# A change to a kernel

A Trainium2 kernel in Tile for eight cores. Each change is traced through the code before it is run; then its result is given, and at the end why.

## The inputs

From the reference program:

~~~python
kernel_name = 'mk_sandwich_d1_jaxref_r4_b49a8e'
~~~

The reference program's inputs, by name, type and shape, before any split over the cores:

~~~text
L0_attn_input_tensor: bfloat16 [8, 1024, 256]
L0_attn_Wx: bfloat16 [512, 256]
L0_attn_Wz: bfloat16 [512, 256]
L0_attn_conv_w: bfloat16 [512, 1, 4]
L0_attn_conv_b: bfloat16 [512]
L0_attn_Wb: bfloat16 [512, 512]
L0_attn_Wc: bfloat16 [512, 512]
L0_attn_Wdt: bfloat16 [8, 512]
L0_attn_b_dt: bfloat16 [8]
L0_attn_log_a: bfloat16 [8]
L0_attn_d_param: bfloat16 [8]
L0_attn_gn_w: bfloat16 [512]
L0_attn_gn_b: bfloat16 [512]
L0_attn_Wout: bfloat16 [256, 512]
L0_ffn_w1: bfloat16 [1024, 256]
L0_ffn_b1: bfloat16 [1024]
L0_ffn_w2: bfloat16 [256, 1024]
L0_ffn_b2: bfloat16 [256]
~~~

## The kernel

This version passes the check below.

~~~python
import ml_dtypes
import numpy as np
import concourse.bass as bass
from concourse import mybir
from concourse.libnrt import PhysicalAddress, logical_to_physical_core_id
from concourse.replica_groups import get_dma_mask_from_physical
AF = mybir.ActivationFunctionType
OP = mybir.AluOpType
BF = mybir.dt.bfloat16
F32 = mybir.dt.float32
EPS = 1e-5
P = 128
def input_shard_spec():
    return {"L0_attn_input_tensor": (("core_a", "core_b", "hbm"), None, None)}
def _bc(ap, n):
    return ap.unsqueeze(len(ap.shape)).to_broadcast([*ap.shape, n])
def kernel(tc, ins, outs):
    nc = tc.nc
    out = outs[0]
    pe, dve, act, pool = nc.tensor, nc.vector, nc.scalar, nc.gpsimd
    x_in = ins["L0_attn_input_tensor"]
    Wx, Wz, Wb, Wc = (ins["L0_attn_" + n] for n in ("Wx", "Wz", "Wb", "Wc"))
    Wdt, Wout = ins["L0_attn_Wdt"], ins["L0_attn_Wout"]
    w1, w2 = ins["L0_ffn_w1"], ins["L0_ffn_w2"]
    xt = x_in[0].rearrange("(t p) d -> p t d", p=P)
    ii = np.arange(P)
    bf = ml_dtypes.bfloat16
    cf32 = np.zeros((P, 4, P), np.float32)
    cf32[:, 0] = ii[:, None] <= ii[None, :]
    cf32[:, 1] = ii[:, None] > ii[None, :]
    cf32[:, 2] = np.eye(P)
    cf32[:, 3] = (ii[:, None] // 64 == ii[None, :] // 64) / 64.0
    d_cf32 = nc.inline_tensor(cf32, name="c_f32")
    d_ident = nc.inline_tensor(np.eye(P).astype(bf), name="c_ident")
    cen = (np.eye(256) - 1.0 / 256).reshape(2, P, 256).transpose(1, 0, 2)
    d_cen = nc.inline_tensor(np.ascontiguousarray(cen).astype(bf), name="c_cen")
    rr = np.zeros((47, 4, 8, P), np.float32)
    for hp in range(4):
        rr[hp:12:4, hp] = 1.0
    for i in range(32):
        rr[15 + i, :, :, i::32] = 1.0
    d_rhs = nc.inline_tensor(rr.reshape(47, 4096).astype(bf), name="c_rhs")
    ll = np.ones((35, 8, 4, P), np.float32)
    for i in range(32):
        for b in range(4):
            ll[3 + i, :, b] = np.where(ii > 32 * b + i, -30000.0, 0.0)
    d_lhs = nc.inline_tensor(ll.reshape(35, 4096).astype(bf), name="c_lhs")
    with (
        tc.sbuf_pool(name="const", bufs=1) as cp,
        tc.sbuf_pool(name="work", bufs=2) as wp,
        tc.psum_pool(name="psA", bufs=4) as psA,
        tc.psum_pool(name="psY", bufs=2) as psY,
        tc.psum_pool(name="psS", bufs=2) as psS,
        tc.tile_pool(name="dram", bufs=1, space=bass.MemoryType.DRAM) as dp,
    ):
        def st(shape, dt, name):
            return cp.tile(shape, dt, name=name)
        def after(a, b):
            tc.add_manual_dep(a.ins, b.ins.name, mybir.DependencyInfo(mybir.DependencyClass.NoSync, mybir.DependencyReason.DATA), reason="order")
            return a
        ET = mybir.EngineType
        ssd_cm = tc.sbuf_pool(name="ssd", bufs=1)
        sp = ssd_cm.__enter__()
        x = st([P, 8, 256], BF, "x")
        ident = st([P, P], BF, "ident")
        cen = st([P, 2, 256], BF, "cen")
        cf = st([P, 4, P], F32, "cf")
        cw = st([P, 4, 4], BF, "cw")
        cb = st([P, 4], BF, "cb")
        wdt_n = st([8, 512], BF, "wdt_n")
        won = st([P, 2, 512], BF, "won")
        dpar = st([P, 4], BF, "dpar")
        loga = st([P, 8], BF, "loga")
        bdt = st([P, 8], BF, "bdt")
        gnw = st([P, 4], BF, "gnw")
        gnb = st([P, 4], BF, "gnb")
        b1 = st([P, 8], BF, "b1")
        b2 = st([P, 256], BF, "b2")
        w2n = st([P, 2, 1024], BF, "w2n")
        for q in range(4):
            (nc.scalar if q % 2 else nc.sync).dma_start(out=x[:, 2 * q:2 * q + 2, :], in_=xt[:, 2 * q:2 * q + 2, :])
        nc.gpsimd.dma_start(out=ident[:], in_=d_ident[:, :])
        lnt = nc.scalar.preload_act_table_set("natural_log_exp_and_others")
        nc.gpsimd.dma_start(out=cw[:], in_=ins["L0_attn_conv_w"][:, :, :].rearrange("(c p) o k -> p c (o k)", p=P))
        nc.gpsimd.dma_start(out=cb[:], in_=ins["L0_attn_conv_b"][:].rearrange("(c p) -> p c", p=P))
        for hh in range(2):
            nc.gpsimd.dma_start(out=dpar[hh * 64:(hh + 1) * 64, :], in_=ins["L0_attn_d_param"][:].rearrange("(a b) -> b a", b=2)[hh:hh + 1, :].to_broadcast([64, 4]))
        nc.gpsimd.dma_start(out=wdt_n[:], in_=Wdt[:, :])
        def load_T(w, rows, cols, name, eng):
            t = st([P, cols // P, rows], BF, name)
            for k in range(cols // P):
                eng.dma_start_transpose(out=t[:, k, :], in_=w[:, k * P:(k + 1) * P])
            return t
        wxT = load_T(Wx, 512, 256, "wxT", nc.sync)
        wzT = load_T(Wz, 512, 256, "wzT", nc.sync)
        rhsD = sp.tile([P, 4, 8, P], BF, name="rhsD")
        lhsD = sp.tile([P, 8, 4, P], BF, name="lhsD")
        nc.sync.dma_start(out=cf[:], in_=d_cf32[:, :, :])
        nc.sync.dma_start(out=bdt[:], in_=ins["L0_attn_b_dt"][:].unsqueeze(0).to_broadcast([P, 8]))
        nc.sync.dma_start(out=loga[:], in_=ins["L0_attn_log_a"][:].unsqueeze(0).to_broadcast([P, 8]))
        wbT = load_T(Wb, 512, 512, "wbT", nc.sync)
        wcT = load_T(Wc, 512, 512, "wcT", nc.sync)
        w1T = load_T(w1, 1024, 256, "w1T", nc.sync)
        tri, ups, idf, blk = (cf[:, i, :] for i in range(4))
        zt = st([P, 512], BF, "zt")
        dve.memset(zt[:], 0.0)
        xp = st([P, 4, 1028], BF, "xp")
        dve.memset(xp[:, :, 0:4], 0.0)
        mhalf = st([P, 8], F32, "mhalf")
        pool.memset(mhalf[:], -0.5)
        ones_bf = st([P, P], BF, "ones_bf")
        onesf = st([P, P], F32, "onesf")
        def warm(n):
            psw = psS.tile([P, 512], F32, name="pss")
            for i in range(n):
                pe.matmul(psw[:], lhsT=zt[:, 0:P], rhs=zt[:], start=True, stop=True)
        warm(10)
        def rstd(o, v, s=1.0):
            if s == 1.0:
                pool.tensor_scalar(out=o, in0=v, scalar1=EPS, scalar2=None, op0=OP.add)
            else:
                pool.tensor_scalar(out=o, in0=v, scalar1=s, scalar2=EPS, op0=OP.mult, op1=OP.add)
            return pool.tensor_tensor(out=o, in0=o, in1=mhalf[:, 0:o.shape[-1]], op=OP.pow)
        def ln_stats(src, mv):
            bst = wp.tile([P, 6], F32, name="bst", bufs=4)
            dve.bn_stats(out=bst[:], in_=src)
            dve.bn_aggr(out=mv, in_=bst[:])
        xnT = st([P, 2, 1024], BF, "xnT")
        mv1 = st([P, 8, 2], F32, "mv1")
        rs1 = st([P, 8], F32, "rs1")
        xn = st([P, 8, 256], BF, "xn")
        cwf = st([P, 16], F32, "cwf")
        cbf = st([P, 4], F32, "cbf")
        dpf = st([P, 4], F32, "dpf")
        dg = st([P, 8, P], BF, "dg")
        dgd = st([P, 4, P], BF, "dgd")
        epst = st([P, 1], F32, "epst")
        dve.memset(epst[:], EPS)
        def ln1_stats(q):
            q2 = slice(2 * q, 2 * q + 2)
            bst = [wp.tile([P, 6], F32, name="bst", bufs=4) for _ in range(2)]
            for i in range(2):
                dve.bn_stats(out=bst[i][:], in_=x[:, 2 * q + i, :])
            for i in range(2):
                dve.bn_aggr(out=mv1[:, 2 * q + i, :], in_=bst[i][:])
            act.activation(out=rs1[:, q2], in_=mv1[:, q2, 1], func=AF.Ln, bias=epst[:])
            return act.activation(out=rs1[:, q2], in_=rs1[:, q2], func=AF.Exp, scale=-0.5)
        def ln1_apply(q):
            ps = psY.tile([P, 2, 256], BF, name="psy")
            for t in (2 * q, 2 * q + 1):
                a = dve.tensor_scalar(out=xn[:, t, :], in0=x[:, t, :], scalar1=mv1[:, t, 0:1], scalar2=rs1[:, t:t + 1], op0=OP.subtract, op1=OP.mult)
                for k in range(2):
                    pe.transpose(ps[:, k, (t % 2) * P:(t % 2 + 1) * P], xn[:, t, k * P:(k + 1) * P], ident[:])
            return a, act.copy(out=xnT[:, :, q * 256:(q + 1) * 256], in_=ps[:])
        with tc.manual_schedule(engines={ET.Activation, ET.DVE}):
            ln1_stats(0)
            ln1_stats(1)
            ln1_apply(0)
            warm(3)
            ln1_apply(1)
            warm(3)
            ln1_stats(2)
            ln1_stats(3)
            ln1_apply(2)
            xnl, xnc = ln1_apply(3)
        pool.tensor_copy(cwf[:], cw[:].rearrange("p a b -> p (a b)"))
        pool.tensor_copy(cbf[:], cb[:])
        for i in range(8):
            pool.tensor_scalar(out=dg[:, i, :], in0=ident[:], scalar1=cwf[:, i:i + 1], scalar2=None, op0=OP.mult)
        pool.memset(ones_bf[:], 1.0)
        pool.memset(onesf[:], 1.0)
        inv_p = st([P, P], BF, "inv_p")
        pool.memset(inv_p[:], 1.0 / P)
        sz = st([P, 4, 1024], BF, "sz")
        xc = st([P, 4, 1024], BF, "xc")
        def proj(wT, src, kk, m, n):
            ps = psA.tile([P, 512], F32, name="psa")
            for k in range(kk):
                pe.matmul(ps[:], lhsT=wT[:, k, m * P:(m + 1) * P], rhs=src[:, k, n * 512:(n + 1) * 512], start=k == 0, stop=k == kk - 1)
            return ps
        def conv_pe(m, n):
            ps = psA.tile([P, 512], F32, name="psa")
            for j in range(4):
                pe.matmul(ps[:], lhsT=dg[:, m * 4 + j, :], rhs=xp[:, m, 1 + j + n * 512:1 + j + (n + 1) * 512], start=j == 0, stop=j == 3)
            act.activation(out=xc[:, m, n * 512:(n + 1) * 512], in_=ps[:], func=AF.Silu, bias=cbf[:, m:m + 1])
        cvl = None
        def conv_dve(m, n):
            nonlocal cvl
            acc = wp.tile([P, 512], F32, name="cacc", bufs=4)
            for j in range(4):
                src = xp[:, m, 1 + j + n * 512:1 + j + (n + 1) * 512]
                w = cwf[:, m * 4 + j:m * 4 + j + 1]
                if j == 0:
                    dve.tensor_scalar(out=acc[:], in0=src, scalar1=w, scalar2=None, op0=OP.mult)
                else:
                    cvl = dve.scalar_tensor_tensor(out=acc[:], in0=src, scalar=w, in1=acc[:], op0=OP.mult, op1=OP.add)
            return act.activation(out=xc[:, m, n * 512:(n + 1) * 512], in_=acc[:], func=AF.Silu, bias=cbf[:, m:m + 1])
        for n in range(2):
            for m in (2, 3, 0, 1):
                ps = proj(wxT, xnT, 2, m, n)
                o = (act.copy if m < 2 or n else dve.tensor_copy)(out=xp[:, m, 4 + n * 512:4 + (n + 1) * 512], in_=ps[:])
                after(o, xnc if m < 2 or n else xnl)
                xpl = o
        after(nc.scalar.preload_act_table_set("silu_and_others"), xpl)
        for n in range(2):
            for m in range(2 - n):
                conv_pe(m, n)
            for m in (2, 3, 1)[:2 + n]:
                last = conv_dve(m, n)
        pool.tensor_copy(dpf[:], dpar[:])
        for i in range(4):
            dgl = pool.tensor_scalar(out=dgd[:, i, :], in0=ident[:], scalar1=dpf[:, i:i + 1], scalar2=None, op0=OP.mult)
        late = []
        for hh in range(2):
            late.append(nc.gpsimd.dma_start(out=rhsD[hh * 64:hh * 64 + 47, :, :, :].rearrange("p h c i -> p (h c i)"), in_=d_rhs[:, :]))
            late.append(nc.gpsimd.dma_start(out=lhsD[hh * 64 + 12:hh * 64 + 47, :, :, :].rearrange("p c b j -> p (c b j)"), in_=d_lhs[:, :]))
        late.append(nc.gpsimd.dma_start(out=w2n[:], in_=w2[:, :].rearrange("(t p) k -> p t k", p=P)))
        late.append(nc.gpsimd.dma_start(out=cen[:], in_=d_cen[:, :, :]))
        late.append(nc.gpsimd.dma_start(out=won[:], in_=Wout[:, :].rearrange("(t p) k -> p t k", p=P)))
        late.append(nc.gpsimd.dma_start(out=gnw[:], in_=ins["L0_attn_gn_w"][:].rearrange("(c p) -> p c", p=P)))
        late.append(nc.gpsimd.dma_start(out=gnb[:], in_=ins["L0_attn_gn_b"][:].rearrange("(c p) -> p c", p=P)))
        late.append(nc.gpsimd.dma_start(out=b1[:], in_=ins["L0_ffn_b1"][:].rearrange("(c p) -> p c", p=P)))
        late.append(nc.gpsimd.dma_start(out=b2[:], in_=ins["L0_ffn_b2"][:].unsqueeze(0).to_broadcast([P, 256])))
        for d in late:
            after(d, dgl)
        for n in range(2):
            for m in range(4):
                ps = proj(wzT, xnT, 2, m, n)
                zl = act.activation(out=sz[:, m, n * 512:(n + 1) * 512], in_=ps[:], func=AF.Silu)
        xtk = sp.tile([P, 8, 512], BF, name="xtk")
        bw = sp.tile([P, 8, 512], BF, name="bw")
        def tok_major(dst, src, m):
            nc.sync.dma_start_transpose(out=dst[:, :, m * P:(m + 1) * P], in_=src[:, m, :])
        for m in range(4):
            tok_major(xtk, xc, m)
        wdtT = st([P, 4, 8], BF, "wdtT")
        pst = psS.tile([P, 4, 8], BF, name="pss")
        for k in range(4):
            pe.transpose(pst[:, k, :], wdt_n[:, k * P:(k + 1) * P], ident[0:8, 0:8])
        after(dve.tensor_copy(wdtT[:], pst[:]), cvl)
        bT = st([P, 4, 1024], BF, "bT")
        cT = st([P, 4, 1024], BF, "cT")
        def b_unit(m, n, e):
            ps = proj(wbT, xc, 4, m, n)
            return (act.copy if e is act else e.tensor_copy)(out=bT[:, m, n * 512:(n + 1) * 512], in_=ps[:])
        b_unit(0, 0, act)
        for m in (1, 2):
            after(b_unit(m, 0, dve), cvl)
        psd = psS.tile([P, 64], F32, name="pss")
        for c in range(8):
            for k in range(4):
                pe.matmul(psd[:, c * 8:(c + 1) * 8], lhsT=xc[:, k, c * P:(c + 1) * P], rhs=wdtT[:, k, :], start=k == 0, stop=k == 3)
        w1s = st([P, 2, 1024], BF, "w1s")
        w2s = st([P, 8, 256], BF, "w2s")
        woc = st([P, 4, 256], BF, "woc")
        al2 = st([P, 2], F32, "al2")
        cm = st([P, 2, 256], BF, "cm")
        def wprep(i):
            if i < 4:
                k = i // 2
                if i % 2 == 0:
                    act.activation(out=w1s[:, k, :], in_=w1T[:, k, :], func=AF.Sign)
                else:
                    return dve.tensor_tensor(out=w1T[:, k, :], in0=w1T[:, k, :], in1=w1s[:, k, :], op=OP.mult)
            elif i < 6:
                k = i - 4
                act.activation(out=w2s[:, 4 * k:4 * k + 4, :].rearrange("p a b -> p (a b)"), in_=w2n[:, k, :], func=AF.Abs, accum_out=al2[:, k:k + 1])
            else:
                k = i - 6
                act.activation(out=w2n[:, k, :], in_=w2n[:, k, :], func=AF.Sign)
        dt_order = tc.manual_schedule(engines={ET.DVE, ET.Activation})
        dt_order.__enter__()
        lnx = after(nc.scalar.preload_act_table_set("natural_log_exp_and_others"), last)
        after(lnx, zl)
        dtr = st([P, 2, 4, 8], F32, "dtr")
        for b in range(2):
            dve.tensor_tensor(out=dtr[:, b].rearrange("p a c -> p c a"), in0=psd[:].rearrange("p (c a b) -> p c a b", b=2, a=4)[:, :, :, b],
                              in1=bdt[:].rearrange("p (a b) -> p a b", b=2)[:, :, b].unsqueeze(1).to_broadcast([P, 8, 4]), op=OP.add)
        dts = st([P, 64], F32, "dts")
        dtf = dtr[:].rearrange("p b a c -> p (b a c)")
        sab = st([P, 64], F32, "sab")
        dve.scalar_tensor_tensor(out=sab[:], in0=dtf, scalar=-1.0, in1=dtf, op0=OP.mult, op1=OP.min)
        after(act.activation(out=sab[:], in_=sab[:], func=AF.Exp), lnx)
        act.activation(out=sab[:], in_=sab[:], func=AF.Ln, bias=1.0)
        dve.scalar_tensor_tensor(out=dts[:], in0=dtf, scalar=0.0, in1=sab[:], op0=OP.max, op1=OP.add)
        ea = st([P, 2, 4], F32, "ea")
        fe = act.activation(out=ea[:], in_=loga[:].rearrange("p (a b) -> p b a", b=2), func=AF.Exp)
        after(fe, lnx)
        dA = st([P, 2, 64], F32, "dA")
        ldt = st([P, 64], F32, "ldt")
        dve.tensor_scalar(out=ldt[:], in0=dts[:], scalar1=1e-30, scalar2=None, op0=OP.max)
        act.activation(out=ldt[:], in_=ldt[:], func=AF.Ln)
        for s in range(2):
            dve.scalar_tensor_tensor(out=dA[:, s].rearrange("p (h c) -> p h c", c=8), in0=dts[:].rearrange("p (h c) -> p h c", c=8), scalar=(-1.0, 1.0)[s],
                                     in1=_bc(ea[:].rearrange("p a b -> p (a b)"), 8), op0=OP.mult, op1=OP.mult)
        b_unit(3, 0, dve)
        b_unit(0, 1, dve)
        wprep(4)
        wprep(5)
        psc = psS.tile([P, 4, P], F32, name="pss")
        pe.matmul(psc[0:64, 0, :], lhsT=dA[:, 0], rhs=tri, start=True, stop=True)
        pe.matmul(psc[0:64, 1, :], lhsT=dA[:, 1], rhs=tri, start=True, stop=False)
        pe.matmul(psc[0:64, 1, :], lhsT=ldt[:], rhs=idf, start=False, stop=True)
        pe.matmul(psc[:, 2, 0:64], lhsT=ups, rhs=dA[:, 0], start=True, stop=False)
        pe.matmul(psc[:, 2, 0:64], lhsT=idf, rhs=ldt[:], start=False, stop=True)
        pe.matmul(psc[:, 3, 0:64], lhsT=onesf[:], rhs=dA[:, 0], start=True, stop=True)
        ecum = st([64, P], BF, "ecum")
        act.activation(out=ecum[:], in_=psc[0:64, 0, :], func=AF.Exp)
        b_unit(1, 1, act)
        wprep(0)
        b_unit(2, 1, act)
        b_unit(3, 1, act)
        wprep(2)
        escr = dp.tile([2, 4096], BF, name="escr")
        E = st([P, 4, 1024], BF, "E")
        spl = st([64, 3, P], BF, "spl")
        spn = st([64, 3, 4, P], BF, "spn")
        rem = st([64, 2, P], F32, "rem")
        def split(o, v, rm):
            n = o.shape[2] if len(o.shape) == 4 else 0
            w = (lambda a: a.unsqueeze(1).to_broadcast([64, n, P])) if n else (lambda a: a)
            f = (lambda r: o[:, r, 0]) if n else (lambda r: o[:, r])
            dve.tensor_copy(o[:, 0], w(v))
            dve.tensor_tensor(out=rm, in0=v, in1=f(0), op=OP.subtract)
            dve.tensor_copy(o[:, 1], w(rm))
            dve.tensor_tensor(out=rm, in0=rm, in1=f(1), op=OP.subtract)
            return dve.tensor_copy(o[:, 2], w(rm))
        split(spl[:], psc[0:64, 0, :], rem[:, 0])
        spe = split(spn[:], psc[0:64, 1, :], rem[:, 1])
        tok_major(bw, bT, 0)
        nc.sync.dma_start(out=escr[:].rearrange("b (h i) -> (b h) i", i=P), in_=ecum[:])
        wdec = st([P, 2, 4, 8], F32, "wdec")
        act.activation(out=wdec[:].rearrange("p b a c -> p (b a c)"), in_=psc[:, 2, 0:64], func=AF.Exp)
        cdec = st([P, 2, 4, 8], F32, "cdec")
        act.activation(out=cdec[:].rearrange("p b a c -> p (b a c)"), in_=psc[:, 3, 0:64], func=AF.Exp)
        rhs2 = rhsD[:].rearrange("(a q) h c i -> q a (h c i)", a=2)
        for r in range(3):
            nc.gpsimd.dma_start(out=rhs2[12 + r], in_=spl[:, r, :])
        for m in (1, 2):
            tok_major(bw, bT, m)
        for hh in range(2):
            for r in range(3):
                (nc.sync if hh else nc.gpsimd).dma_start(out=lhsD[hh * 64 + 4 * r:hh * 64 + 4 * r + 4, :, :, :].rearrange("p c b j -> p c (b j)"), in_=spn[hh * 32:(hh + 1) * 32, r, :, :].rearrange("p b j -> p (b j)"))
        tok_major(bw, bT, 3)
        for n in range(2):
            for hh in range(2):
                nc.sync.dma_start(out=E[hh * 64:(hh + 1) * 64, :, n * 512:(n + 1) * 512], in_=escr[hh:hh + 1, :].rearrange("o (a t) -> o a t", a=4)[:, :, n * 512:(n + 1) * 512].to_broadcast([64, 4, 512]))
        cdh = st([P, 4, 8], F32, "cdh")
        for hh in range(2):
            pool.tensor_copy(cdh[hh * 64:(hh + 1) * 64, :, :], cdec[hh * 64:(hh + 1) * 64, hh, :, :])
        dt_order.__exit__(None, None, None)
        def centre_wo():
            for j in range(2):
                ps = psA.tile([P, 2, 256], F32, name="psa")
                for i in range(2):
                    k = 2 * j + i
                    for d in range(2):
                        pe.matmul(ps[:, i, :], lhsT=won[:, d, k * P:(k + 1) * P], rhs=cen[:, d, :], start=d == 0, stop=d == 1)
                wop.append(ps)
        wop = []
        def woc_out(j, e):
            (dve.tensor_copy if e is dve else act.copy)(out=woc[:, 2 * j:2 * j + 2, :], in_=wop[j][:])
        ct = E
        def b_weight(c, e, behind=None):
            for b in range(2):
                v = bw[:, c, :].rearrange("p (a b q) -> p a b q", b=2, q=64)[:, :, b]
                o = e.tensor_tensor(out=v, in0=v, in1=_bc(wdec[:, b, :, c], 64), op=OP.mult)
                if behind is not None:
                    after(o, behind)
            return o
        def ct_part(m, n, e):
            ns = slice(n * 512, (n + 1) * 512)
            return e.tensor_tensor(out=ct[:, m, ns], in0=cT[:, m, ns], in1=E[:, m, ns], op=OP.mult)
        y = xp[:, :, 4:1028]
        ysz = st([P, 4, 1024], BF, "ysz")
        yst = st([P, 3, 4, 6], F32, "yst")
        ys3 = st([P, 2, 4], F32, "ys3")
        def decay(c):
            if c > 7:
                return None
            pd = [psA.tile([P, 4, P], F32, name="psa") for g in range(2)]
            for g in range(2):
                for b in range(4):
                    for j in range(2):
                        hs, js = slice(g * 64, g * 64 + 47), slice(j * 64, (j + 1) * 64)
                        pe.matmul(pd[g][js, :, 32 * b:32 * b + 32], lhsT=lhsD[hs, c, b, js], rhs=rhsD[hs, :, c, 32 * b:32 * b + 32], start=True, stop=True)
            ls = []
            for g in range(2):
                l = wp.tile([P, 4, P], BF, name="L", bufs=6)
                act.activation(out=l[:], in_=pd[g][:], func=AF.Exp)
                ls.append(l)
            return ls
        def scores(c):
            if c > 7:
                return None
            cs = slice(c * P, (c + 1) * P)
            ps = [psA.tile([P, 4, P], F32, name="psa") for g in range(2)]
            for g in range(2):
                for hp in range(4):
                    for j in range(2):
                        hs, js = slice(g * 64, (g + 1) * 64), slice(c * P + j * 64, c * P + (j + 1) * 64)
                        pe.matmul(ps[g][j * 64:(j + 1) * 64, hp, :], lhsT=bT[hs, hp, js], rhs=cT[hs, hp, cs], start=True, stop=True)
            return ps
        def masked(ps, ls):
            if ps is None:
                return None
            Ms = []
            for g in range(2):
                m = wp.tile([P, 4, P], BF, name="M", bufs=4)
                dve.tensor_tensor(out=m[:], in0=ps[g][:], in1=ls[g][:], op=OP.mult)
                Ms.append(m)
            return Ms
        def state_in(c):
            if c > 6:
                return None
            pss = psS.tile([P, 4, 64], F32, name="pss")
            for hp in range(4):
                for hh in range(2):
                    hq = slice(hp * P + hh * 64, hp * P + (hh + 1) * 64)
                    pe.matmul(pss[hh * 64:(hh + 1) * 64, hp, :], lhsT=bw[:, c, hq], rhs=xtk[:, c, hq], start=True, stop=True)
            return pss
        b1f = st([P, 8], F32, "b1f")
        b2s = st([P, 1], F32, "b2s")
        b2c = st([P, 256], BF, "b2c")
        pool.tensor_copy(b1f[:], b1[:])
        order = tc.manual_schedule(engines={ET.PE, ET.DVE, ET.Activation})
        order.__enter__()
        def al_ops():
            dve.tensor_reduce(out=b2s[:], in_=b2[:], op=OP.add, axis=mybir.AxisListType.X)
            dve.tensor_scalar(out=b2s[:], in0=b2s[:], scalar1=1.0 / 256, scalar2=None, op0=OP.mult)
            dve.tensor_scalar(out=b2c[:], in0=b2[:], scalar1=b2s[:], scalar2=None, op0=OP.subtract)
            for k in range(2):
                dve.tensor_scalar(out=al2[:, k:k + 1], in0=al2[:, k:k + 1], scalar1=1.0 / 1024, scalar2=None, op0=OP.mult)
            for k in range(2):
                dve.tensor_scalar(out=cm[:, k, :], in0=cen[:, k, :], scalar1=al2[:, k:k + 1], scalar2=None, op0=OP.mult)
        Ls = {}
        for i in range(8):
            m, n = i % 4, i // 4
            ps = proj(wcT, xc, 4, m, n)
            (dve.tensor_copy if n == 0 and m % 2 else act.copy)(out=cT[:, m, n * 512:(n + 1) * 512], in_=ps[:])
            if i == 0:
                wprep(6)
                after(wprep(1), spe)
            elif i == 1:
                wprep(7)
                wprep(3)
            elif i == 2:
                al_ops()
            elif i == 3:
                L0 = decay(0)
            elif i == 4:
                ps0 = scores(0)
                b_weight(0, pool)
                bl = b_weight(1, pool)
                ctl = after(ct_part(0, 0, pool), bl)
                b_weight(2, pool, ctl)
                M = masked(ps0, L0)
            elif i == 5:
                Ls[1] = decay(1)
                for m in range(1, 4):
                    ct_part(m, 0, dve)
            elif i == 6:
                psn = scores(1)
                ct_part(0, 1, dve)
                ct_part(1, 1, dve)
            elif i == 7:
                Ls[2] = decay(2)
        S = None
        def gate_y(t, behind):
            ts = slice(t * P, (t + 1) * P)
            after(pool.tensor_tensor(out=ysz[:, :, ts], in0=y[:, :, ts], in1=sz[:, :, ts], op=OP.mult), behind)
        for c in range(8):
            cs = slice(c * P, (c + 1) * P)
            pss = state_in(c)
            Mn = masked(psn, Ls.get(c + 1))
            if c < 7:
                Sn = wp.tile([P, 4, 64], BF, name="Sn", bufs=3)
                if S is None:
                    dve.tensor_copy(Sn[:], pss[:])
                else:
                    tmp = wp.tile([P, 4, 64], F32, name="stmp")
                    stl = pool.tensor_tensor(out=tmp[:], in0=S[:], in1=_bc(cdh[:, :, c], 64), op=OP.mult)
                    after(stl, ctl)
                    dve.tensor_tensor(out=Sn[:], in0=tmp[:], in1=pss[:], op=OP.add)
                if c == 6:
                    for t in range(2):
                        gate_y(t, stl)
            if c == 0:
                ct_part(2, 1, dve)
                ct_part(3, 1, dve)
            if c == 7:
                warm(3)
            if 0 < c < 5:
                b_weight(c + 2, pool, stl)
            psy = psY.tile([P, 4, P], F32, name="psy")
            ya = [psy[:, hp, :] for hp in range(4)]
            if c == 7:
                ps7 = psS.tile([P, P], F32, name="pss")
                ya[3] = ps7[:]
            for hp in range(4):
                for hh in range(2):
                    hq = slice(hp * P + hh * 64, hp * P + (hh + 1) * 64)
                    pe.matmul(ya[hp][hh * 64:(hh + 1) * 64], lhsT=xtk[:, c, hq], rhs=M[hh][:, hp, :], start=hp == 0 or c == 7 and hp == 3, stop=False)
            for hp in range(4):
                for hh in range(2):
                    hs = slice(hh * 64, (hh + 1) * 64)
                    pe.matmul(ya[hp][hs], lhsT=dgd[hs, hp, hs], rhs=xc[hs, hp, cs], start=False, stop=S is None and hp == 3)
            if S is not None:
                for hp in range(4):
                    for hh in range(2):
                        hs = slice(hh * 64, (hh + 1) * 64)
                        pe.matmul(ya[hp][hs], lhsT=S[hs, hp, :], rhs=ct[hs, hp, cs], start=False, stop=hp == 3 or c == 7 and hp == 2)
            Ls[c + 3], psn = decay(c + 3), scores(c + 2)
            M = Mn
            if c < 7:
                S = Sn
            if c < 7:
                act.copy(out=y[:, :, cs], in_=psy[:])
            bns = {2: [(0, 0), (3, 0)], 3: [(1, 0), (2, 0)], 5: [(0, 1), (1, 1), (3, 1)], 6: [(2, 1)], 7: [(0, 2), (1, 2), (2, 2), (3, 2), (0, 3), (1, 3), (2, 3), (3, 3)]}
            for hp, a in bns.get(c, ()):
                lo, hi = ((0, 256), (256, 640), (640, 896), (896, 1024))[a]
                src = ya[hp] if a == 3 else y[:, hp, lo:hi]
                if hp < 3:
                    dve.bn_stats(out=yst[:, hp, a, :], in_=src)
                else:
                    jk = wp.tile([P, 512], BF, name="jk")
                    act.activation(out=jk[:, 0:hi - lo], in_=src, func=AF.Copy, scale=1.0 / 1024, accum_out=ys3[:, 0, a:a + 1])
                    act.activation(out=jk[:, 0:hi - lo], in_=src, func=AF.Square, scale=1.0 / 32, accum_out=ys3[:, 1, a:a + 1])
        act.copy(out=y[:, 3, cs], in_=ya[3])
        act.copy(out=y[:, 0:3, cs], in_=psy[:, 0:3, :])
        centre_wo()
        woc_out(0, act)
        gmv = st([P, 4, 2], F32, "gmv")
        for hp in range(3):
            dve.bn_aggr(out=gmv[:, hp, :], in_=yst[:, hp, :, :].rearrange("p a b -> p (a b)"))
        dve.tensor_reduce(out=gmv[:, 3, :], in_=ys3[:], op=OP.add, axis=mybir.AxisListType.X)
        gms = st([P, 4], F32, "gms")
        gmq = st([P, 4], F32, "gmq")
        gmg = st([P, 4], F32, "gmg")
        mve = st([P, 8], F32, "mve")
        pool.tensor_scalar(out=mve[:], in0=mv1[:, :, 1], scalar1=EPS, scalar2=None, op0=OP.add)
        dve.tensor_tensor(out=gms[:, 0:3], in0=gmv[:, 0:3, 0], in1=gmv[:, 0:3, 0], op=OP.mult)
        w2p = []
        def w2_scaled(j):
            ps = (psA if j < 2 else psY).tile([P, 2, 256], F32, name="psa" if j < 2 else "psy")
            for i in range(2):
                k = 2 * j + i
                for d in range(2):
                    pe.matmul(ps[:, i, :], lhsT=w2n[:, d, k * P:(k + 1) * P], rhs=cm[:, d, :], start=d == 0, stop=d == 1)
            w2p.append(ps)
        def w2_out(j, e, a=0, b=2):
            (dve.tensor_copy if e is dve else act.copy)(out=w2s[:, 2 * j + a:2 * j + b, :], in_=w2p[j][:, a:b, :])
        w2_scaled(0)
        psg = psS.tile([P, 4, 2], F32, name="pss")
        pe.matmul(psg[:], lhsT=blk, rhs=gmv[:], start=True, stop=False)
        pe.matmul(psg[:, 0:3, 1], lhsT=blk, rhs=gms[:, 0:3], start=False, stop=True)
        act.activation(out=gmq[:], in_=psg[:, :, 0], func=AF.Square)
        woc_out(1, dve)
        w2_out(0, act)
        for j in range(1, 4):
            w2_scaled(j)
        psa1 = psS.tile([P, 8], F32, name="pss")
        for m in range(8):
            for k in range(2):
                pe.matmul(psa1[:, m:m + 1], lhsT=w1T[:, k, m * P:(m + 1) * P], rhs=ones_bf[:, 0:1], start=k == 0, stop=k == 1)
        gvar = st([P, 4], F32, "gvar")
        dve.tensor_tensor(out=gvar[:], in0=psg[:, :, 1], in1=gmq[:], op=OP.subtract)
        dve.tensor_scalar(out=gvar[:], in0=gvar[:], scalar1=0.0, scalar2=EPS, op0=OP.max, op1=OP.add)
        dve.tensor_tensor(out=gmg[:], in0=psg[:, :, 0], in1=gnw[:], op=OP.mult)
        w2_out(1, dve, 0, 1)
        act.activation(out=gvar[:], in_=gvar[:], func=AF.Ln)
        act.activation(out=gvar[:], in_=gvar[:], func=AF.Exp, scale=-0.5)
        w2_out(1, act, 1, 2)
        gsc = st([P, 4], F32, "gsc")
        gbi = st([P, 4], F32, "gbi")
        wg = st([P, 4, 256], BF, "wg")
        wbi = st([P, 4, 256], BF, "wbi")
        dve.tensor_tensor(out=gsc[:], in0=gvar[:], in1=gnw[:], op=OP.mult)
        dve.tensor_tensor(out=gms[:], in0=gvar[:], in1=gmg[:], op=OP.mult)
        def scaled_wo(o, k, sc, e):
            if e is act:
                act.activation(out=o[:, k, :], in_=woc[:, k, :], func=AF.Copy, scale=sc[:, k:k + 1])
            else:
                e.tensor_scalar(out=o[:, k, :], in0=woc[:, k, :], scalar1=sc[:, k:k + 1], scalar2=None, op0=OP.mult)
        scaled_wo(wg, 0, gsc, dve)
        scaled_wo(wg, 2, gsc, act)
        dve.tensor_tensor(out=gbi[:], in0=gnb[:], in1=gms[:], op=OP.subtract)
        scaled_wo(wg, 1, gsc, dve)
        scaled_wo(wg, 3, gsc, act)
        for k in range(3):
            scaled_wo(wbi, k, gbi, dve)
        scaled_wo(wbi, 3, gbi, act)
        al1 = st([P, 8], F32, "al1")
        ssd_cm.__exit__(None, None, None)
        ffn_cm = tc.sbuf_pool(name="ffn", bufs=1, reuse_waits="tile")
        fp = ffn_cm.__enter__()
        x1 = st([P, 8, 256], BF, "x1")
        x2T = xn[:].rearrange("p (a t) d -> p a (t d)", a=2)
        hT = st([P, 8, 1024], BF, "hT")
        yo = xnT[:].rearrange("p a (t d) -> p (a t) d", d=256)
        sq2 = st([P, 8], F32, "sq2")
        rs2 = st([P, 8], F32, "rs2")
        sq3 = st([P, 8], F32, "sq3")
        rs3 = st([P, 8], F32, "rs3")
        mv4 = st([P, 8, 2], F32, "mv4")
        rs4 = st([P, 8], F32, "rs4")
        ot = out[0].rearrange("(t p) d -> p t d", p=P)
        def rstd_act(o, v, s):
            act.activation(out=o, in_=v, func=AF.Ln, bias=epst[:], scale=s)
            act.activation(out=o, in_=o, func=AF.Exp, scale=-0.5)
        def sq_sum(src, o, **kw):
            jk = wp.tile([P, 256], BF, name="jq", bufs=4)
            return act.activation(out=jk[:, 0:256], in_=src, func=AF.Square, accum_out=o, **kw)
        ap = {}
        def yn_k(q, k, e):
            qs = slice(q * 256, (q + 1) * 256)
            if e is act:
                act.activation(out=ysz[:, k, qs], in_=y[:, k, qs], func=AF.Identity, scale=gsc[:, k:k + 1], bias=gbi[:, k:k + 1])
            else:
                return e.tensor_scalar(out=ysz[:, k, qs], in0=y[:, k, qs], scalar1=gsc[:, k:k + 1], scalar2=gbi[:, k:k + 1], op0=OP.mult, op1=OP.add)
        def gate(t, n, e=dve):
            ts = slice(t * P, (t + n) * P)
            return e.tensor_tensor(out=ysz[:, :, ts], in0=ysz[:, :, ts], in1=sz[:, :, ts], op=OP.mult)
        def mm(t):
            q, i = t // 2, t % 2
            if q == 0:
                ap[t] = psA.tile([P, 256], F32, name="psa")[:]
            elif i == 0:
                a = (psA if q < 2 else psY).tile([P, 2, 256], F32, name="psa" if q < 2 else "psy")
                ap[t], ap[t + 1] = a[:, 0, :], a[:, 1, :]
            for k in range(4):
                pe.matmul(ap[t], lhsT=ysz[:, k, t * P:(t + 1) * P], rhs=woc[:, k, :], start=k == 0, stop=k == 3)
        def mm_first():
            ts = [slice(i * P, (i + 1) * P) for i in range(2)]
            ap[0], ap[1] = (psA.tile([P, 256], F32, name="psa")[:] for i in range(2))
            for k0 in (0, 2):
                for i in range(2):
                    for k in (k0, k0 + 1):
                        pe.matmul(ap[i], lhsT=ysz[:, k, ts[i]], rhs=wg[:, k, :], start=k == 0, stop=False)
            for i in range(2):
                for k in range(4):
                    pe.matmul(ap[i], lhsT=sz[:, k, ts[i]], rhs=wbi[:, k, :], start=False, stop=k == 3)
        cov = st([P, 8], F32, "cov")
        x2s, pts = {}, {}
        def ln2(t):
            sq_sum(ap[t], sq2[:, t:t + 1], scale=1.0 / 16)
        def covar(t):
            jk = wp.tile([P, 256], BF, name="jt", bufs=2)
            dve.tensor_tensor_reduce(out=jk[:], in0=ap[t], in1=x[:, t, :], scale=2.0 / 256, scalar=0.0, op0=OP.mult, op1=OP.add, accum_out=cov[:, t:t + 1])
        def var3(q):
            for t in (2 * q, 2 * q + 1):
                dve.scalar_tensor_tensor(out=sq3[:, t:t + 1], in0=sq2[:, t:t + 1], scalar=rs2[:, t:t + 1], in1=cov[:, t:t + 1], op0=OP.mult, op1=OP.add)
            for t in (2 * q, 2 * q + 1):
                dve.scalar_tensor_tensor(out=sq3[:, t:t + 1], in0=sq3[:, t:t + 1], scalar=rs2[:, t:t + 1], in1=mve[:, t:t + 1], op0=OP.mult, op1=OP.add)
        def rs(o, v, q):
            q2 = slice(2 * q, 2 * q + 2)
            return rstd(o[:, q2], v[:, q2])
        def rs3_of(q):
            o = rs3[:, 2 * q:2 * q + 2]
            return pool.tensor_tensor(out=o, in0=sq3[:, 2 * q:2 * q + 2], in1=mhalf[:, 0:2], op=OP.pow)
        def res1(t):
            dve.scalar_tensor_tensor(out=x1[:, t, :], in0=ap[t], scalar=rs2[:, t:t + 1], in1=x[:, t, :], op0=OP.mult, op1=OP.add)
        def x2_dve(t):
            q, i = t // 2, t % 2
            if i == 0:
                x2s[q] = wp.tile([P, 2, 256], BF, name="x2", bufs=3)
            dve.tensor_scalar(out=x2s[q][:, i, :], in0=x1[:, t, :], scalar1=mv1[:, t, 0:1], scalar2=rs3[:, t:t + 1], op0=OP.subtract, op1=OP.mult)
        def x2_pe(t):
            q, i = t // 2, t % 2
            if q not in pts:
                pts[q] = psY.tile([P, 2, 256], BF, name="psy")
            for k in range(2):
                pe.transpose(pts[q][:, k, i * P:(i + 1) * P], x2s[q][:, i, k * P:(k + 1) * P], ident[:])
        def x2_tile(t):
            x2_dve(t)
            x2_pe(t)
        def x2_out(q):
            dve.tensor_copy(x2T[:, :, q * 256:(q + 1) * 256], pts[q][:])
        def ffn_first(m, q):
            ps = psY.tile([P, 256], F32, name="psy") if (m, q) == (3, 0) else psA.tile([P, 256], F32, name="psa")
            for k in range(2):
                pe.matmul(ps[:], lhsT=w1s[:, k, m * P:(m + 1) * P], rhs=x2T[:, k, q * 256:(q + 1) * 256], start=k == 0, stop=k == 1)
            return act.activation(out=hT[:, m, q * 256:(q + 1) * 256], in_=ps[:], func=AF.Gelu, scale=al1[:, m:m + 1], bias=b1f[:, m:m + 1])
        def ffn_bias(a, n):
            pe.matmul(a, lhsT=inv_p[:], rhs=b2c[:].unsqueeze(1).to_broadcast([P, n, 256]) if n > 1 else b2c[:], start=True, stop=False)
        def ffn_second(a, t, m, stop):
            pe.matmul(a, lhsT=hT[:, m, t * P:(t + 1) * P], rhs=w2s[:, m, :], start=False, stop=stop)
        def residual(a, t):
            dve.scalar_tensor_tensor(out=yo[:, t, :], in0=a, scalar=rs4[:, t:t + 1], in1=x1[:, t, :], op0=OP.mult, op1=OP.add)
        acc = {}
        def open_acc(q):
            if q not in acc:
                if q < 3:
                    a = psS.tile([P, 2, 256], F32, name="pss")
                    ffn_bias(a[:], 2)
                    acc[q] = [a[:, 0, :], a[:, 1, :]]
                else:
                    a, b = psS.tile([P, 256], F32, name="pss"), psY.tile([P, 256], F32, name="psy")
                    ffn_bias(a[:], 1)
                    ffn_bias(b[:], 1)
                    acc[q] = [a[:], b[:]]
        def second(q, m):
            open_acc(q)
            for i in range(2 if q < 3 else 1):
                ffn_second(acc[q][i], 2 * q + i, m, m == 7 and (i == 1 or q == 3))
        done = []
        def step(s):
            if s < 32:
                ge = ffn_first(s % 8, s // 8)
                if s == 31:
                    after(nc.scalar.preload_act_table_set("natural_log_exp_and_others"), ge)
            while len(done) < (s - 2 if s < 14 else {26: 24, 27: 25, 28: 26, 29: 27, 30: 27, 31: 28}.get(s, s - 1)):
                q, m = len(done) // 8, len(done) % 8
                second(q, m)
                done.append(m)
        def norm(t):
            ln_stats(acc[t // 2][t % 2], mv4[:, t, :])
            rstd(rs4[:, t:t + 1], mv4[:, t, 1:2])
        def res2(q):
            for i in range(2):
                residual(acc[q][i], 2 * q + i)
        def gather(tiles):
            p0 = tiles[0]
            land = fp.tile([P, 8, len(tiles), 256], BF, name=f"land{p0}")
            with tc.collective(replica_groups=[list(range(8))], shared_outs=[land[:]], sems=len(tiles), stream=str(p0)) as cc:
                for arm in tc.SwitchCoreId([ET.Pool, ET.SP]):
                    lg = int(arm.logical)
                    r = lg % 8
                    def phys(k):
                        return logical_to_physical_core_id(k, arm.node_id_4)
                    if r:
                        tgt = PhysicalAddress.from_phys(phys(lg - r), node_id=arm.node_id_4)
                        mask = get_dma_mask_from_physical(phys(lg), phys(lg - r))
                        for t in tiles:
                            cc.remote_dma(land[:, r, t - p0, :], yo[:, t, :], remote_sem=cc.sems[t - p0], pid=tgt.pnc, routing_id=tgt.rid, dma_engine_mask=mask)
                    else:
                        cc.wait_entry_barrier(synchronizes=[land[:]])
                        n = sum(bin(get_dma_mask_from_physical(phys(lg + k), phys(lg))).count("1") for k in range(1, 8))
                        for t in tiles:
                            for u in {4: (4, 5), 5: (), 6: (6, 7), 7: ()}.get(t, (t,)):
                                nc.sync.dma_start(out=ot[:, u, :], in_=yo[:, u, :])
                            cc.wait_inc(cc.sems[t - p0], n, acquire=[land[:, :, t - p0, :]])
                            nc.sync.dma_start(out=out[1:8, :, :].rearrange("k (t p) d -> p k t d", p=P)[:, :, t, :], in_=land[:, 1:8, t - p0, :])
        for k in range(4):
            yn_k(2, k, pool)
        gate(4, 1, pool)
        gate(5, 1, pool)
        dve.tensor_scalar(out=al1[:], in0=psa1[:], scalar1=1.0 / 256, scalar2=None, op0=OP.mult)
        mm_first()
        for k in range(2):
            yn_k(1, k, dve)
            yn_k(1, 2 + k, act)
        w2_out(2, dve)
        gate(2, 1)
        gate(3, 1)
        mm(2)
        mm(3)
        open_acc(0)
        open_acc(1)
        ln2(0)
        ln2(1)
        rstd_act(rs2[:, 0:2], sq2[:, 0:2], 1.0)
        w2_out(3, act)
        covar(0)
        covar(1)
        for t in range(2):
            dve.scalar_tensor_tensor(out=sq3[:, t:t + 1], in0=sq2[:, t:t + 1], scalar=rs2[:, t:t + 1], in1=cov[:, t:t + 1], op0=OP.mult, op1=OP.add)
        for t in range(2):
            act.activation(out=rs3[:, t:t + 1], in_=sq3[:, t:t + 1], func=AF.Ln, scale=rs2[:, t:t + 1], bias=mve[:, t:t + 1])
        for t in range(2):
            act.activation(out=rs3[:, t:t + 1], in_=rs3[:, t:t + 1], func=AF.Exp, scale=-0.5)
        ln2(2)
        ln2(3)
        pts[0] = psY.tile([P, 2, 256], BF, name="psy")
        mm(4)
        r1 = rs(rs2, sq2, 1)
        gl = nc.scalar.preload_act_table_set("gelu_and_others")
        res1(0)
        res1(1)
        x2_tile(0)
        x2_tile(1)
        mm(5)
        x2_out(0)
        covar(2)
        covar(3)
        def pool_yn(behind):
            for k in range(3):
                after(yn_k(3, k, pool), behind)
        between = {
            0: lambda: (var3(1), pool_yn(rs3_of(1)), res1(2), res1(3)),
            4: lambda: ln2(4),
            5: lambda: (x2_dve(2), x2_dve(3), ln2(5), yn_k(3, 3, pool), rs(rs2, sq2, 2)),
            6: lambda: (x2_pe(2), x2_pe(3), x2_out(1), covar(4), covar(5), gate(6, 2), var3(2), rs3_of(2), res1(4), res1(5)),
            11: lambda: (norm(0), norm(1), x2_dve(4), x2_dve(5)),
            12: lambda: (mm(6), mm(7), ln2(6), ln2(7), rs(rs2, sq2, 3)),
            13: lambda: (x2_pe(4), x2_pe(5), x2_out(2), covar(6), covar(7), residual(acc[0][0], 0), var3(3), rs3_of(3), residual(acc[0][1], 1), res1(6), res1(7), gather(range(0, 2))),
            20: lambda: (norm(2), x2_dve(6), x2_dve(7), norm(3)),
            21: lambda: (x2_pe(6), x2_pe(7), residual(acc[1][0], 2), x2_out(3)),
            22: lambda: (residual(acc[1][1], 3), gather(range(2, 4))),
            25: lambda: (norm(4), norm(5)),
            26: lambda: res2(2),
        }
        for s in range(32):
            step(s)
            if s in between:
                between[s]()
        for m, ks in ((4, (0, 1)), (5, (2, 3)), (6, (4,)), (7, (5, 6, 7))):
            ffn_second(acc[3][0], 6, m, m == 7)
            for k in ks:
                ffn_second(acc[3][1], 7, k, k == 7)
        for i in range(2):
            ln_stats(acc[3][i], mv4[:, 6 + i, :])
        for t in (6, 7):
            rstd_act(rs4[:, t:t + 1], mv4[:, t, 1:2], 1.0)
            residual(acc[3][t - 6], t)
        order.__exit__(None, None, None)
        gather(range(4, 8))
        ffn_cm.__exit__(None, None, None)
~~~

## The check

Each version is built for the chip and then run in the instruction-level simulator with its race detector on. The run must end, and the outputs must be finite and agree with the reference within bounds. A version can fail by a data race, a semaphore race, a deadlock, NaN or inf, wrong values, a read of memory that it has not written, or a refusal by the build. The simulator fills memory that was never written with NaN and refuses most reads of bytes that still belong to an earlier tile. Tile gives a tile its slot at its first write; tiles of one tag take their slots in the order in which the code first writes them, while other ready work may be reordered; a deadlock over slots is found when the kernel is built.

## Change 1, to the kernel above

~~~diff
--- before.py
+++ after.py
@@ -453,7 +453,7 @@
                 b_weight(0, pool)
                 bl = b_weight(1, pool)
                 ctl = after(ct_part(0, 0, pool), bl)
-                b_weight(2, pool, ctl)
+                ctl = after(ct_part(2, 1, pool), b_weight(2, pool, ctl))
                 M = masked(ps0, L0)
             elif i == 5:
                 Ls[1] = decay(1)
@@ -486,7 +486,6 @@
                     for t in range(2):
                         gate_y(t, stl)
             if c == 0:
-                ct_part(2, 1, dve)
                 ct_part(3, 1, dve)
             if c == 7:
                 warm(3)
~~~

### Trace

1. Hunk 1, in the `elif i == 4:` arm: `b_weight(2, pool, ctl)` becomes the predecessor of a new `ct_part(2, 1, pool)`, and `ctl` is rebound to that new instruction. It touches `cT[:, 2, 512:1024]`, `E[:, 2, 512:1024]` (named `ct`), `bw` chunk 2 and the GpSimd queue. Hunk 2, at `c == 0`: `ct_part(2, 1, dve)` is removed and `ct_part(3, 1, dve)` stays. No pool tag, PSUM bank or shape changes.

2. Operand legality. `ct_part` issues `e.tensor_tensor(out=ct[:, m, ns], in0=cT[:, m, ns], in1=E[:, m, ns], op=OP.mult)`. With m=2, n=1 each operand is [128, 512] bf16 and lies in SBUF, in a `cp` tile. Of the on-chip memories, the Trainium skill's GPSIMD page denies that engine only PSUM, so the operands lie where it can reach them.

3. Can the new order edges form a cycle? `after(a, b)` puts a behind b. Chunk 2 of `b_weight` stays behind the old `ctl`, which is `ct_part(0, 0, pool)`, and the new multiply follows the second half of chunk 2. The later `after(stl, ctl)` puts the state multiplies behind the new multiply. This GpSimd chain needs `bw`, `wdec`, `E` and `cT`. `bw` comes from `tok_major`, `wdec` from `psc`, and `E` from the `escr` DMAs. None of these needs the chunk loop, so the edges run forward only.

4. Who writes `E[:, 2, 512:1024]` before the multiply? The loop `for n in range(2): for hh in range(2):` issues DMAs into `E[hh * 64:(hh + 1) * 64, :, n * 512:(n + 1) * 512]`. For n=1 and both hh they cover all 128 partitions and all four m. They precede the multiply in the code, so that read has a tracked writer.

5. Who writes `cT[:, 2, 512:1024]` before the multiply? The writer is `(dve.tensor_copy if n == 0 and m % 2 else act.copy)(out=cT[:, m, n * 512:(n + 1) * 512], in_=ps[:])` with `m, n = i % 4, i // 4`.
 - i=0 to 3 give n=0 and m=0, 1, 2, 3: columns 0:512 of each m.
 - i=4 gives m=0, n=1: `cT[:, 0, 512:1024]`, written before the arm runs.
 - i=5 gives m=1, n=1.
 - i=6 gives m=2, n=1: the needed bytes.
 - i=7 gives m=3, n=1.
 The new multiply is traced in the arm of i=4, two trips before its source is written.

6. Could dependency tracking still put it after the i=6 copy? Dependencies come from the access history in code order. When the multiply is traced, no write to `cT[:, 2, 512:1024]` is in that history, so no read-after-write wait arises. The i=6 `act.copy` is traced afterwards and therefore gets a write-after-read wait on the multiply. The order is thus fixed the wrong way round: the read always comes first, with no race.

7. Could older valid contents stand there? `cT = st([P, 4, 1024], BF, "cT")` is a named tile in `const` with `bufs=1`, and its only writer is the copy of step 5. Nothing clears it earlier. The slot exists from the i=0 copy on, but these 512 columns hold the simulator's never-written fill.

8. Where would the values go? They overwrite `E[:, 2, 512:1024]` in place. The matmul `pe.matmul(ya[hp][hs], lhsT=S[hs, hp, :], rhs=ct[hs, hp, cs], ...)` with hp=2 reads those columns for c=4 to 7, so NaN would reach `psy` and then `y`.

9. Comparison with the removed line and its neighbours. At `c == 0` all eight `cT` copies had been traced, so the old DVE call had its source. The retained `ct_part(0, 1, dve)` and `ct_part(1, 1, dve)` run in the arm of i=6 on halves written at i=4 and i=5, and `ct_part(3, 1, dve)` follows i=7. Only the moved call precedes its writer.

10. Ranking. No deadlock, illegal operand or race is found. The certain fault on every schedule is the GpSimd read of `cT[:, 2, 512:1024]` before its first write. NaN in `E` and downstream is its consequence, so the forecast is a failure by a read of unwritten memory.

Verdict before the run: it reads memory that it has not written, or goes out of bounds (chance of passing: 2 in 100).

### Result

The version read memory that it had not written, or went out of bounds.

~~~text
concourse.bass_interp.WorkerFailure: Worker process crashed during simulation: 1 (exit code 1), 2 (exit code 1), 3 (exit code 1), 4 (exit code 1), 5 (exit code 1), 6 (exit code 1), 7 (exit code 1), 8 (exit code 1)
Worker 1 raised RuntimeError: Attempt to read data for sbuf tensor cT_429 (id: 64) accessed memory that's uninitialized
(The other workers' errors are in this exception's `raised`, and on stderr.)
~~~

## Trying a fix

Steps 5 and 7 found this fault: the uninitialized sbuf tensor `cT_429` is `cT`, read in `cT[:, 2, 512:1024]`. The repair must trace the GpSimd multiply after the i=6 copy; that arm suits, keeping it on GpSimd behind chunk 2 and before the chunk loop.

~~~diff
--- before.py
+++ after.py
@@ -454,5 +454,5 @@
                 bl = b_weight(1, pool)
                 ctl = after(ct_part(0, 0, pool), bl)
-                ctl = after(ct_part(2, 1, pool), b_weight(2, pool, ctl))
+                ctl = b_weight(2, pool, ctl)
                 M = masked(ps0, L0)
             elif i == 5:
@@ -464,4 +464,5 @@
                 ct_part(0, 1, dve)
                 ct_part(1, 1, dve)
+                ctl = after(ct_part(2, 1, pool), ctl)
             elif i == 7:
                 Ls[2] = decay(2)
~~~

The i=6 copy is traced before its arm, so the multiply now waits for it, and the matmuls of c=4 to 7 wait for the product. The new risk is a cycle, because `stl` stands behind a GpSimd instruction that needs an Activation copy. That copy needs only projection work placed before the chunk loop, so the edges run forward. No buffer is added, and a pass is expected. Chance of passing: 93 in 100.

The patched version passed the check.

The pass confirms that tracing the multiply at i=6 cures the fault; the patched version was not run on a chip. The call stays on GpSimd behind chunk 2 and ahead of the state multiplies, giving up only its place at i=4. By the same tracking rule the arm of i=7 should also serve. The forecast's "needs only projection work" is false: in Activation's manual order the copy also follows the exponentials of `decay(0)` and `decay(1)`, which precede the chunk loop too.

## Why change 1 failed

The deciding rule comes from how Tile tracks dependencies: by its access history, an access to a tile waits only for accesses to that same tile traced before it. Before the change the call stood at `c == 0`, after all eight copies into `cT`. A chip would be harmed as well (not run): the multiply would use whatever bytes lay in SBUF, and `E`, as `ct`, feeds the matmuls for c=4 to 7.

The trace in hindsight. The forecast of the trace was right. Step 5 decided it by placing the write at i=6, and step 6 added that tracking orders the copy after the read. Step 3 misses one detail where it says that the edges run forward only: Python evaluates `ct_part(2, 1, pool)` before `b_weight(2, pool, ctl)`, so the multiply is traced first and its order edge points at an instruction traced later. That edge closes no cycle that the build found, for the version ran until the read. The NaN that steps 8 and 10 expected downstream was not reached, since the simulator stopped at the read. The patched version runs the same multiply on GpSimd, which bears out the operands of step 2 in the simulator. It traces chunk 2 first, keeps the multiply behind it and the state multiplies behind the multiply, and builds without a deadlock.

To carry over. When a call is moved earlier inside an unrolled loop, compute from the loop's index arithmetic the trip that writes each slice it reads; Tile makes a read wait only for writers already traced.
